# A change to a kernel

A Trainium2 kernel in raw Bass. Each change is traced through the code before it is run; then its result is given, and at the end why.

## The inputs

From the reference program:

~~~python
kernel_name = 'mk_prb_d1_jaxref_r8_58dbd1'
_drawn_inputs = setup_inputs
def setup_inputs(seed: int=0):
    np.random.seed(seed)
    _w = jnp.asarray
    def _L0_attn_setup():
        import jax, jax.numpy as jnp
        import numpy as np
        import math
        H = 16
        EPS = 1e-05
        key = jax.random.key(seed)
        ks = jax.random.split(key, 4)
        B, T, D = (2, 256, 128)
        s = 1.0 / math.sqrt(D)
        return {'x': jax.random.normal(ks[0], (B, T, D), dtype=jnp.float32), 'ln_g': jnp.ones((D,), jnp.float32), 'ln_b': jnp.zeros((D,), jnp.float32), 'Wq': jax.random.normal(ks[1], (D, D), jnp.float32) * s, 'bq': jnp.zeros((D,), jnp.float32), 'Wk': jax.random.normal(ks[2], (D, D), jnp.float32) * s, 'bk': jnp.zeros((D,), jnp.float32), 'Wv': jax.random.normal(ks[3], (D, D), jnp.float32) * s, 'bv': jnp.zeros((D,), jnp.float32)}
    _L0_attn_in = _L0_attn_setup()
    def _L0_ffn_setup():
        import jax, jax.numpy as jnp
        import numpy as np
        B, S, DIM = (2, 256, 128)
        HID = 256
        E, NSH, TOPK = (8, 2, 2)
        def _ffn(x, w1, w2, w3):
            return jax.nn.silu(x @ w1.T) * (x @ w3.T) @ w2.T
        key = jax.random.key(seed)
        ks = jax.random.split(key, 8)
        sc = 0.02
        return {'x': jax.random.normal(ks[0], (B, S, DIM), jnp.float32), 'router_w': jax.random.normal(ks[1], (E, DIM), jnp.float32) * sc, 'expert_bias': jnp.zeros((E,), jnp.float32), 'w1': jax.random.normal(ks[2], (E, HID, DIM), jnp.float32) * sc, 'w3': jax.random.normal(ks[3], (E, HID, DIM), jnp.float32) * sc, 'w2': jax.random.normal(ks[4], (E, DIM, HID), jnp.float32) * sc, 'sw1': jax.random.normal(ks[5], (NSH, HID, DIM), jnp.float32) * sc, 'sw3': jax.random.normal(ks[6], (NSH, HID, DIM), jnp.float32) * sc, 'sw2': jax.random.normal(ks[7], (NSH, DIM, HID), jnp.float32) * sc}
    _L0_ffn_in = _L0_ffn_setup()
    _d = {'L0_attn_x': _L0_attn_in['x'], 'L0_attn_ln_g': _L0_attn_in['ln_g'], 'L0_attn_ln_b': _L0_attn_in['ln_b'], 'L0_attn_Wq': _L0_attn_in['Wq'], 'L0_attn_bq': _L0_attn_in['bq'], 'L0_attn_Wk': _L0_attn_in['Wk'], 'L0_attn_bk': _L0_attn_in['bk'], 'L0_attn_Wv': _L0_attn_in['Wv'], 'L0_attn_bv': _L0_attn_in['bv'], 'L0_ffn_router_w': _L0_ffn_in['router_w'], 'L0_ffn_expert_bias': _L0_ffn_in['expert_bias'], 'L0_ffn_w1': _L0_ffn_in['w1'], 'L0_ffn_w3': _L0_ffn_in['w3'], 'L0_ffn_w2': _L0_ffn_in['w2'], 'L0_ffn_sw1': _L0_ffn_in['sw1'], 'L0_ffn_sw3': _L0_ffn_in['sw3'], 'L0_ffn_sw2': _L0_ffn_in['sw2']}
    _x0 = _d['L0_attn_x']
    _d['L0_attn_x'] = jax.random.normal(jax.random.fold_in(jax.random.key(seed), 1), (16, 512, 128), dtype=_x0.dtype)
    del _x0
    return _d
def setup_inputs(seed=0):
    import zlib
    import numpy as np
    out = dict(_drawn_inputs(seed))
    spreads = {'L0_attn_ln_g': (1.0, 0.6),
     'L0_attn_ln_b': (0.0, 0.391),
     'L0_attn_bq': (0.0, 2.0),
     'L0_attn_bk': (0.0, 2.0),
     'L0_attn_bv': (0.0, 0.401),
     'L0_ffn_expert_bias': (0.0, 0.8)}
    factors = {'L0_ffn_router_w': 8.0,
     'L0_ffn_w1': 8.0,
     'L0_ffn_w3': 8.0,
     'L0_ffn_w2': 8.0,
     'L0_ffn_sw1': 4.926,
     'L0_ffn_sw3': 4.899,
     'L0_ffn_sw2': 4.91}
    for name, (base, spread) in spreads.items():
        noise = np.random.default_rng([zlib.crc32(name.encode()), seed]).standard_normal(out[name].shape)
        drawn = base * np.exp(spread * noise) if base else spread * noise
        out[name] = jnp.asarray(drawn.astype(out[name].dtype))
    for name, factor in factors.items():
        out[name] = (out[name] * factor).astype(out[name].dtype)
    return out
~~~

## The kernel

This version passes the check below. Parts that the changes do not touch are left out, as marked.

~~~python
from contextlib import ExitStack
import concourse.bass as bass
from concourse import mybir
F32 = mybir.dt.float32
F32R = mybir.dt.float32r
U32 = mybir.dt.uint32
ALU = mybir.AluOpType
ACT = mybir.ActivationFunctionType
AX_X = mybir.AxisListType.X
P = 128
EPS = 1e-5
TERMS = 4
# ... lines 13 to 19 left out
TOP_K = 2
BANKS = 3
FAR_BELOW = -3.0e38
def prenorm_attention_moe(nc, x, vecs, wqkv, experts, router, router_bias, rank, tile_no, tri, ident_in, out):
# ... lines 24 to 27 left out
    NB = T // P
    TB = B * NB
    HC = HID // P
    HEADS = 16
    DH = D // HEADS
    GROUPS = HEADS // GROUP
    SCALE = float(DH) ** -0.5
    ROWS = DH * TERMS
    G_ALL = B * GROUPS
    TILES = (TOP_K * B * T + E * (T - 1)) // T
    SPARE = TILES - TOP_K * B
    REGION = B * T + T
    SLOTS = E * REGION + SPARE * T
    assert D == P and ROWS * GROUP == P and T == 512 and B % 2 == 0 and GROUPS == 4 and NB == 4
    assert tile_no.shape[0] >= TILES >= B
    def scratch(name, shape):
        return nc.dram_tensor(name, shape, F32, kind="Internal").ap()
    slots_dram = scratch("slots_dram", [SLOTS, D])
    routed_dram = scratch("routed_dram", [TILES * T, D])
    base_dram = scratch("base_dram", [B, P, NB, D])
    with ExitStack() as outer:
        def keep(name, shape, dt):
            return outer.enter_context(nc.sbuf_tensor(name, shape, dt))
        ident = keep("ident", [P, P], F32)
        xn = keep("xn", [P, TB, D], F32)
        r2 = keep("r2", [P, TB], F32)
        picks = [keep(f"pick{k}", [P, TB], F32) for k in range(TOP_K)]
        slots = [keep(f"slot{k}", [P, TB], U32) for k in range(TOP_K)]
        tile_expert = keep("tile_expert", [P, TILES], U32)
        tile_slot = keep("tile_slot", [P, TILES], U32)
        logits = keep("logits", [P, TB, E], F32)
        rank8 = keep("rank8", [P, E], F32)
        numbers = keep("numbers", [P, TILES], F32)
        before = keep("before", [P, P], F32)
        ones = keep("ones", [P, P], F32)
        zeros = keep("zeros", [P, NB, D], F32)
        shared_w = keep("shared_w", [P, 1, 2, NE - E, 3 * HID], F32R)
        env = locals()
        with nc.sbuf_tensor("xnT", [P, B, T], F32) as xnT:
            route_block(nc, {**env, "xnT": xnT})
            shared_block(nc, {**env, "xnT": xnT})
        routed_block(nc, env)
        attention_block(nc, env)
def attention_block(nc, env):
    vecs, wqkv, out = (env[k] for k in ("vecs", "wqkv", "out"))
    B, T, D, NB, NE, HID, DH, HEADS, GROUPS, ROWS, G_ALL, SCALE = (
        env[k] for k in ("B", "T", "D", "NB", "NE", "HID", "DH", "HEADS", "GROUPS", "ROWS", "G_ALL", "SCALE"))
    routed_dram, base_dram, ident, xn_all, r2_all, picks, slots = (
        env[k] for k in ("routed_dram", "base_dram", "ident", "xn", "r2", "picks", "slots"))
    LAST_PREP = B - 2
    with ExitStack() as ctx:
        def sb(name, shape, dt):
            return ctx.enter_context(nc.sbuf_tensor(name, shape, dt))
        def sem(name):
            return ctx.enter_context(nc.semaphore(name))
        vec = sb("vec", [P, 5], F32)
        bq_scaled = sb("bq_scaled", [P, 1], F32)
        wp_raw = sb("wp_raw", [P, 3, D], F32)
        wp_hi = sb("wp_hi", [P, 3, D], F32R)
        wp_lo = sb("wp_lo", [P, 3, D], F32R)
        xn = sb("xn_tile", [P, 2, NB, D], F32)
        xa = sb("xa", [P, NB, D], F32)
        r2 = sb("r2_tile", [P, NB], F32)
        slot = sb("slot_tile", [P, TOP_K, NB], U32)
        pick = sb("pick_tile", [P, TOP_K, NB], F32)
        routed = sb("routed", [P, TOP_K, NB, D], F32)
        base = sb("base", [P, 2, NB, D], F32)
        total = sb("total", [P, 2, NB, D], F32)
        xaT = sb("xaT", [P, T], F32)
        xaT_hi = sb("xaT_hi", [P, T], F32R)
        xaT_lo = sb("xaT_lo", [P, T], F32R)
        qT = sb("qT", [P, T], F32)
        kT = sb("kT", [P, T], F32)
        vT = sb("vT", [P, T], F32)
        q_terms = sb("q_terms", [P, 2, TERMS, T], F32R)
        k_terms = sb("k_terms", [P, 2, TERMS, T], F32R)
        q_stack = sb("q_stack", [P, GROUPS, GROUP, T], F32R)
        k_stack = sb("k_stack", [P, GROUPS, T], F32R)
        v_one = sb("v_one", [P, 2, NB, HEADS, DH + 1], F32)
        maxima = sb("maxima", [P, 2, GROUP * NB], F32)
        shift = sb("shift", [GROUP * NB, 2, P], F32R)
        probs = sb("probs", [P, PROBS_RING, GROUP, T], F32)
        oT = sb("oT", [P, T], F32)
        recip = sb("recip", [P, NB, GROUP], F32)
        fence = sb("fence", [P, 1], F32)
        attn = sb("attn", [P, 2, NB, D], F32)
        ps_scores = ctx.enter_context(nc.psum_tensor("ps_scores", [P, BANKS, T], F32))
        ps_scoresT = ctx.enter_context(nc.psum_tensor("ps_scoresT", [P, BANKS, T], F32))
        ps_out = ctx.enter_context(nc.psum_tensor("ps_out", [P, T], F32))
        ps_misc = ctx.enter_context(nc.psum_tensor("ps_misc", [P, T], F32))
        params_loaded = sem("params_loaded")
        consts_ready = sem("consts_ready")
        pool_consts = sem("pool_consts")
        dve_cleared = sem("dve_cleared")
        xn_loaded = [sem("xn_loaded0"), sem("xn_loaded1")]
        r2_taken = sem("r2_taken")
        xa_ready = sem("xa_ready")
        picked = sem("picked")
        gathered = [sem("gathered0"), sem("gathered1")]
        base_loaded = [sem("base_loaded0"), sem("base_loaded1")]
        total_step = sem("total_step")
        total_stored = [sem("total_stored0"), sem("total_stored1")]
        misc_filled = sem("misc_filled")
        misc_emptied = sem("misc_emptied")
        xa_hi_ready = sem("xa_hi_ready")
        xa_lo_ready = sem("xa_lo_ready")
        hi_terms = sem("hi_terms")
        lo_terms = sem("lo_terms")
        stacks_loaded = [sem(f"stacks_loaded{g}") for g in range(GROUPS)]
        scores_ready = sem("scores_ready")
        maxima_ready = sem("maxima_ready")
        shift_loaded = sem("shift_loaded")
        scoresT_ready = sem("scoresT_ready")
        probs_ready = sem("probs_ready")
        pv_done = sem("pv_done")
        oT_ready = sem("oT_ready")
        recip_ready = sem("recip_ready")
        PARAM_DMAS = 2
        TOTAL = TOP_K + 3
        USES = 2 * GROUPS + 5
        block = ctx.enter_context(nc.Block())
        LEAD_USES = 10
        LEAD_M = 5
        PREP_BEFORE = (0, 1, 2, 4)
        def misc_before(b, g):
            if not isinstance(b, int):
                return b * USES + (LEAD_USES + 2 * g - 1 + PREP_BEFORE[g])
            G = b * GROUPS + g
            prep = 5 * min(b, LAST_PREP)
            if b < LAST_PREP:
                prep += PREP_BEFORE[g]
            elif b == LAST_PREP:
                prep += 1 if g else 0
            else:
                prep += 1
            return LEAD_USES + max(G - 1, 0) + min(G, G_ALL - 1) + prep
        def use_m(b, g):
            return misc_before(b, g)
        def use_t(b, g):
            last = isinstance(b, int) and b == B - 1 and g == GROUPS - 1
            return misc_before(b, g) + (0 if last else 1)
        def use_prep(b, g, n):
            first = isinstance(b, int) and b == 0 and g == 0
            return misc_before(b, g) + (1 if first else 2) + n
        def use_of(kind, n):
            lead = {"xa": 0, "q": 1, "k": 2, "v": 3, "vt": 4}[kind]
            if isinstance(n, int) and n == 0:
                return lead
            if kind == "vt":
                return use_prep(n - 1, 0, 0)
            if isinstance(n, int) and n == 1:
                return LEAD_M + 1 + lead
            g, k = {"xa": (1, 0), "q": (2, 0), "k": (2, 1), "v": (3, 0)}[kind]
            return use_prep(n - 2, g, k)
        def bank(g, par, k):
            ring = 2 * GROUPS * GROUP * NB
            at = (par * GROUPS + g) * GROUP * NB + k
            if at >= BANKS:
                return at % BANKS, BANKS
            last = max(v for v in range(ring) if v % BANKS == at)
            return at, at + ring - last
        def batches(eng, body):
            body(0, 0)
            body(1, 1)
            with eng.Fori(1, B // 2 - 1) as pair:
                body(pair * 2, 0)
                body(pair * 2 + 1, 1)
            body(B - 2, 0)
# ... lines 196 to 202 left out
        def has_next(b):
            return not isinstance(b, int) or b < B - 1
        def half(b, par):
            return b // 2 if isinstance(b, int) else (b - par) // 2
        @block.sync
        def _(sp):
            def load_xn(n, par):
                if not (isinstance(n, int) and n < 3):
                    sp.wait_ge(xa_ready, n - 1)
                src = xn_all[:, bass.ds(n * NB, NB), :]
                sp.dma_start(xn[:, par], src).then_inc(xn_loaded[par], 16)
            sp.dma_start(vec[:, :], vecs).then_inc(params_loaded, 16)
            sp.dma_start(wp_raw[:, :, :], wqkv).then_inc(params_loaded, 16)
            def load_base(n, par):
                if not (isinstance(n, int) and n < 2):
                    sp.wait_ge(total_step, (n - 1) * TOTAL)
                src = base_dram[n] if isinstance(n, int) else base_dram[bass.ds(n, 1)].rearrange("o p n d -> (o p) n d")
                sp.dma_start(base[:, par], src).then_inc(base_loaded[par], 16)
            def store_total(n, par):
                sp.wait_ge(total_step, n * TOTAL + TOTAL)
                dst = out[n] if isinstance(n, int) else out[bass.ds(n, 1)].rearrange("o t d -> (o t) d")
                sp.dma_start(dst.rearrange("(n p) d -> p n d", p=P), total[:, par]).then_inc(total_stored[par], 16)
            def load_stacks(n, par, g, freed):
                sp.wait_ge(lo_terms, n * 2 + 2)
                if freed is not None:
                    sp.wait_ge(scoresT_ready, freed)
                rows = GROUP * DH
                sp.dma_start(k_stack[:, g, :].bitcast(F32),
                             k_terms[g * rows:(g + 1) * rows, par].bitcast(F32)).then_inc(stacks_loaded[g], 16)
                for j in range(GROUP):
                    h = g * GROUP + j
                    sp.dma_start(q_stack[j * ROWS:(j + 1) * ROWS, g, j, :].bitcast(F32),
                                 q_terms[h * DH:(h + 1) * DH, par].bitcast(F32)).then_inc(stacks_loaded[g], 16)
            def load_shift(g, par, emptied):
                sp.wait_ge(misc_emptied, emptied)
                for j in range(GROUP):
                    row = j * ROWS + SHIFT_SLOT
                    sp.dma_start(q_stack[row:row + 1, g, j, :].bitcast(F32),
                                 shift[j * NB:(j + 1) * NB, par, :].bitcast(F32)).then_inc(shift_loaded, 16)
            load_xn(1, 1)
            load_base(0, 0)
            sp.wait_ge(pool_consts, 1)
            for g in range(GROUPS):
                if g < 2:
                    sp.wait_ge(dve_cleared, g + 1)
                else:
                    sp.wait_ge(pool_consts, g)
                load_stacks(0, 0, g, None)
            load_shift(0, 0, LEAD_M + 1)
            def body(b, par):
                for g in range(GROUPS):
                    G = b * GROUPS + g
                    if g == 0 and prepares(b):
                        load_xn(b + 2, par)
                    if not at_end(b, g):
                        load_shift((g + 1) % GROUPS, (g + 1) % 2, use_m(b, g) + 1)
                    if g == 1 and has_next(b):
                        load_base(b + 1, 1 - par)
                    if g == 2 and not (isinstance(b, int) and b == 0):
                        store_total(b - 1, 1 - par)
                    if has_next(b):
                        load_stacks(b + 1, 1 - par, g, (G + 1) * (GROUP * NB))
            batches(sp, body)
            store_total(B - 1, (B - 1) % 2)
            for stored in total_stored:
                sp.wait_ge(stored, 8 * B)
        @block.gpsimd
        def _(pool):
            def wide(v):
                return v.rearrange("p (n o) -> p n o", o=1).broadcast_to([P, NB, D])
            def take_r2(n):
                pool.tensor_copy(r2[:, :], r2_all[:, bass.ds(n * NB, NB)]).then_inc(r2_taken, 1)
            def scale_xn(n, par):
                pool.wait_ge(r2_taken, n)
                pool.wait_ge(misc_filled, use_of("xa", n - 1) + 1)
                pool.wait_ge(xn_loaded[par], (half(n, par) + par) * 16)
                pool.tensor_tensor(xa[:, :, :], xn[:, par], wide(r2[:, :]), ALU.mult).then_inc(xa_ready, 1)
            def take_picks(n):
                for k in range(TOP_K):
                    pool.tensor_copy(slot[:, k, :], slots[k][:, bass.ds(n * NB, NB)]).then_inc(picked, 1)
# ... lines 283 to 291 stand in the diff
            def add_up(n, par):
                step = n * TOTAL
                for k in range(TOP_K):
                    pool.wait_ge(gathered[k], n * (16 * NB) + 16 * NB)
                    pool.tensor_tensor(routed[:, k], routed[:, k], wide(pick[:, k, :]), ALU.mult).then_inc(total_step, 1)
                pool.wait_ge(base_loaded[par], (half(n, par) + 1) * 16)
                if not (isinstance(n, int) and n < 2):
                    pool.wait_ge(total_stored[par], half(n, par) * 16)
                pool.wait_ge(total_step, step + TOP_K)
                pool.tensor_tensor(total[:, par], routed[:, 0], routed[:, 1], ALU.add).then_inc(total_step, 1)
                pool.wait_ge(total_step, step + (TOP_K + 1))
                pool.tensor_tensor(total[:, par], total[:, par], base[:, par], ALU.add).then_inc(total_step, 1)
                last = misc_before(B - 1, GROUPS - 1) + 2 if isinstance(n, int) and n == B - 1 else use_t(n + 1, 0) + 1
                pool.wait_ge(misc_emptied, last)
                pool.wait_ge(total_step, step + (TOP_K + 2))
                pool.tensor_tensor(total[:, par], total[:, par], attn[:, par], ALU.add).then_inc(total_step, 1)
            def split_xa(n):
                pool.wait_ge(xa_hi_ready, n + 1)
                if not (isinstance(n, int) and n == 0):
                    pool.wait_ge(misc_filled, use_of("v", n - 1) + 1)
                pool.tensor_tensor(xaT_lo[:, :], xaT[:, :], xaT_hi[:, :].bitcast(F32),
                                   ALU.subtract).then_inc(xa_lo_ready, 1)
            def split_qk(n, par):
                pool.wait_ge(hi_terms, n * 2 + 1)
                pool.tensor_tensor(q_terms[:, par, LO_SLOT_Q, :], qT[:, :],
                                   q_terms[:, par, HI_SLOTS_Q[0], :].bitcast(F32), ALU.subtract).then_inc(lo_terms, 1)
                pool.wait_ge(hi_terms, n * 2 + 2)
                pool.tensor_tensor(k_terms[:, par, LO_SLOT_K, :], kT[:, :],
                                   k_terms[:, par, HI_SLOTS_K[0], :].bitcast(F32), ALU.subtract).then_inc(lo_terms, 1)
            pool.tensor_tensor(xa[:, :, :], xn_all[:, 0:NB, :], wide(r2_all[:, 0:NB]), ALU.mult).then_inc(xa_ready, 1)
            pool.memset(fence[:, :], 0.0)
            pool.memset(q_terms[:, :, SHIFT_SLOT, :].bitcast(F32), 0.0)
            pool.memset(k_terms[:, :, SHIFT_SLOT, :].bitcast(F32), 1.0).then_inc(pool_consts, 1)
            for n in range(2):
                if n:
                    take_r2(n)
                    scale_xn(n, n)
                pool.memset(q_stack[:, n + 2].bitcast(F32), 0.0).then_inc(pool_consts, 1)
                split_xa(n)
                if n == 0:
                    pool.wait_ge(pool_consts, 1)
                split_qk(n, n)
            def body(b, par):
                if not (isinstance(b, int) and b == 0):
                    take_picks(b - 1)
                if prepares(b):
                    take_r2(b + 2)
                if not (isinstance(b, int) and b == 0):
                    gather(b - 1)
                if prepares(b):
                    scale_xn(b + 2, par)
                if not (isinstance(b, int) and b == 0):
                    add_up(b - 1, 1 - par)
                if prepares(b):
                    split_xa(b + 2)
                    split_qk(b + 2, par)
            batches(pool, body)
            take_picks(B - 1)
            gather(B - 1)
            add_up(B - 1, (B - 1) % 2)
        @block.tensor
        def _(pe):
            def begin(use):
                if not (isinstance(use, int) and use == 0):
                    pe.wait_ge(misc_emptied, use)
            def turn_blocks(use, src):
                begin(use)
                for t in range(NB):
                    last = pe.transpose(ps_misc[:, t * P:(t + 1) * P], src[:, t, :], ident[:, :])
                last.then_inc(misc_filled, 1)
            def prep(kind, n):
                use = use_of(kind, n)
                if kind == "xa":
                    pe.wait_ge(xa_ready, n + 1)
                    turn_blocks(use, xa)
                elif kind == "vt":
                    pe.wait_ge(misc_emptied, use_of("v", n) + 1)
                    turn_blocks(use, vT[:, :].rearrange("p (n q) -> p n q", q=P))
                else:
                    w = "qkv".index(kind)
# ... lines 372 to 421 left out
            def body(b, par):
                for g in range(GROUPS):
# ... lines 424 to 429 left out
                    for m in range(NB):
# ... lines 431 to 436 left out
                        elif not at_start(b, g):
# ... lines 438 to 452 left out
        def _(act):
            act.wait_ge(params_loaded, 16 * PARAM_DMAS)
            def empty(kind, n):
# ... lines 456 to 462 left out
                elif kind == "q":
# ... lines 464 to 466 left out
                elif kind == "k":
# ... lines 468 to 509 left out
        def _(dve):
# ... lines 511 to 515 left out
            dve.tensor_scalar(bq_scaled[:, :], vec[:, 2:3], SCALE, None, ALU.mult)
# ... lines 517 to 536 left out
            def make_shift(use, par):
                dve.wait_ge(misc_filled, use + 1)
                dve.tensor_scalar(shift[:, par, :], ps_misc[0:GROUP * NB, 0:P], -1.0, None,
                                  ALU.mult).then_inc(misc_emptied, 1)
            def finish_output(use, G, g, par, b_before=None):
# ... lines 542 to 551 left out
                dve.tensor_tensor(dst, o[:, :, :, 0:DH], rb, ALU.mult).then_inc(misc_emptied, 1)
# ... lines 553 to 588 left out
def route_block(nc, env):
    x, router, router_bias, rank, tile_no, tri, ident_in = (
        env[k] for k in ("x", "router", "router_bias", "rank", "tile_no", "tri", "ident_in"))
    B, T, D, NB, TB, E, TILES = (env[k] for k in ("B", "T", "D", "NB", "TB", "E", "TILES"))
    slots_dram, ident, xn, r2, logits_all, rank8, numbers, before, ones, zeros, SPARE, SLOTS = (
        env[k] for k in ("slots_dram", "ident", "xn", "r2", "logits", "rank8", "numbers", "before", "ones", "zeros",
                         "SPARE", "SLOTS"))
# ... lines 596 to 600 left out
    with ExitStack() as ctx:
        def sb(name, shape, dt=F32):
            return ctx.enter_context(nc.sbuf_tensor(name, shape, dt))
# ... lines 604 to 723 left out
        def _(dve):
# ... lines 725 to 743 left out
            def coefficients(c):
# ... lines 745 to 747 left out
                dve.scalar_tensor_tensor(out=bias, in0=mean, scalar=-1.0, in1=r,
                                         op0=ALU.mult, op1=ALU.mult).then_inc(coef_step, 1)
                dve.wait_ge(coef_step, done + 3)
                dve.tensor_tensor(vr, var, r, ALU.mult).then_inc(coef_step, 1)
                dve.wait_ge(coef_step, done + 4)
                dve.tensor_tensor(vrr, vr, r, ALU.mult).then_inc(coef_step, 1)
                dve.wait_ge(coef_step, done + 5)
                dve.tensor_scalar(ve2, vrr, EPS, None, ALU.add).then_inc(coef_step, 1)
            def normalise(n):
                dve.wait_ge(coef_step, n // CHUNK * COEF + 3)
                for t in range(n * NB, n * NB + NB // 2):
                    dve.tensor_scalar(xn[:, t, :], xn[:, t, :], coef[:, 1, t:t + 1], coef[:, 2, t:t + 1],
                                      ALU.mult, ALU.add).then_inc(normed[0], 1)
# ... lines 761 to 791 left out
def shared_block(nc, env):
    B, T, D, NB, TB, E, TILES, REGION = (env[k] for k in ("B", "T", "D", "NB", "TB", "E", "TILES", "REGION"))
# ... lines 794 to 808 left out
    with ExitStack() as ctx:
        def sb(name, shape, dt=F32):
            return ctx.enter_context(nc.sbuf_tensor(name, shape, dt))
# ... lines 812 to 820 left out
        slots = [sb(f"slot_in{k}", [P, TB], U32) for k in range(TOP_K)]
        moved = [sb(f"moved{k}", [P, TB]) for k in range(TOP_K)]
# ... lines 823 to 842 left out
        def begin_vector(dve):
            dve.tensor_scalar(region[:, :], rank8[:, :], float(-REGION), float(E * REGION),
                              ALU.mult, ALU.add).then_inc(region_ready, 1)
        def pick(dve, c, part):
# ... lines 847 to 851 left out
            if part == 0:
# ... lines 853 to 858 left out
                dve.tensor_tensor(y1, q1, rank, ALU.mult).then_inc(step, 1)
            elif part == 1:
# ... lines 861 to 865 left out
                dve.scalar_tensor_tensor(out=rs, in0=s1, scalar=FAR_BELOW, in1=lg,
                                         op0=ALU.mult, op1=ALU.add).then_inc(step, 1)
            elif part == 2:
# ... lines 869 to 873 left out
                dve.tensor_tensor(y2, q2, rank, ALU.mult).then_inc(step, 1)
            elif part == 3:
# ... lines 876 to 881 left out
            elif part == 4:
                dve.wait_ge(step, at + BOTH)
                for e in range(E):
                    start = upto[:, c * CB - 1, e:e + 1] if c else 0.0
                    dve.tensor_tensor_scan(up[:, :, e], ones[:, 0:CB], bo[:, :, e], start,
                                           ALU.mult, ALU.add).then_inc(step, 1)
                dve.wait_ge(step, at + (BOTH + E))
                dve.tensor_tensor(ea, up, bo, ALU.subtract).then_inc(step, 1)
            elif part == 7:
# ... lines 891 to 895 left out
                dve.tensor_tensor(o1, pl, s1, ALU.mult).then_inc(step, 1)
                dve.tensor_tensor(o2, pl, s2, ALU.mult).then_inc(step, 1)
# ... lines 898 to 903 left out
        def table(dve, part):
            at = TABLE
            if part == 0:
                dve.wait_ge(placed, CHUNKS + 1)
                dve.tensor_scalar(count[:, :], totals, 1.0 / T, None, ALU.mult).then_inc(step, 1)
# ... lines 909 to 916 left out
            elif part == 1:
                dve.wait_ge(step, at + 4)
                dve.tensor_tensor_scan(tiles_upto[:, :], ones[:, 0:E], tiles[:, :], 0.0,
                                       ALU.mult, ALU.add).then_inc(step, 1)
                dve.tensor_scalar(slots_over[:, :], tiles[:, :], float(-T), float(REGION),
                                  ALU.mult, ALU.add).then_inc(step, 1)
# ... lines 923 to 925 left out
            elif part == 2:
                dve.wait_ge(step, at + 7)
                dve.tensor_reduce(expert_no[:, :], past[:, :, :], AX_X, ALU.add).then_inc(step, 1)
                dve.tensor_tensor(past_slots[:, :, :], past[:, :, :], by_expert(slots_over[:, :], TILES),
                                  ALU.mult).then_inc(step, 1)
                dve.wait_ge(step, at + 9)
                dve.tensor_reduce(shift_of[:, :], past_slots[:, :, :], AX_X, ALU.add).then_inc(step, 1)
            elif part == 3:
                dve.wait_ge(step, at + 10)
                dve.tensor_scalar(tile_expert[:, :], expert_no[:, :], float(E - 1), None, ALU.min).then_inc(step, 1)
                dve.scalar_tensor_tensor(out=tile_slot[:, :], in0=numbers[:, :], scalar=float(T), in1=shift_of[:, :],
                                         op0=ALU.mult, op1=ALU.add).then_inc(step, 1)
                dve.tensor_tensor(diff[:, :], m2[:, :], m1[:, :], ALU.subtract).then_inc(step, 1)
        def rows_of_outputs(dve, part):
            at = TABLE + 13
            if part == 0:
                dve.wait_ge(step, at)
                dve.scalar_tensor_tensor(out=moved_by[:, :], in0=tiles_upto[:, :], scalar=float(T), in1=slots_over[:, :],
                                         op0=ALU.mult, op1=ALU.add).then_inc(step, 1)
                dve.wait_ge(step, at + 1)
                dve.tensor_tensor(moved_by[:, :], moved_by[:, :], region[:, :], ALU.subtract).then_inc(step, 1)
            elif part == 1:
                dve.wait_ge(step, at + 2)
                dve.tensor_tensor(slot1[:, :, :], sel1[:, :, :], by_expert(moved_by[:, :], TB), ALU.mult).then_inc(step, 1)
                dve.tensor_tensor(slot2[:, :, :], sel2[:, :, :], by_expert(moved_by[:, :], TB), ALU.mult).then_inc(step, 1)
            elif part == 2:
# ... lines 952 to 954 left out
            elif part == 3:
# ... lines 956 to 959 left out
        def while_vector(dve, n, u):
# ... lines 961 to 974 left out
            elif 4 <= part < 8:
# ... lines 976 to 1002 left out
        def scatter(pool, scattered):
            for c in range(CHUNKS):
                pool.wait_ge(step, (c + 1) * STEPS)
                for t in range(c * CB, (c + 1) * CB):
                    for k in range(TOP_K):
# ... lines 1008 to 1011 left out
            pool.wait_ge(scattered, 16 * TOP_K * TB)
# ... lines 1013 to 1015 left out
        def end_vector(dve):
# ... lines 1017 to 1021 left out
            dve.tensor_tensor(picks[1][:, :], e_diff[:, :], picks[0][:, :], ALU.mult).then_inc(weight_step, 1)
# ... lines 1023 to 1042 left out
def feed_forward(nc, env, name, rounds, per_round, tokens, result, residual=None, meanwhile=None, by_tile=False,
                 lead=None, turned=False):
    T, D, NB, E, HID, HC = (env[k] for k in ("T", "D", "NB", "E", "HID", "HC"))
# ... lines 1046 to 1054 left out
    with ExitStack() as ctx:
        def sb(label, shape, dt):
            return ctx.enter_context(nc.sbuf_tensor(f"{name}_{label}", shape, dt))
# ... lines 1058 to 1273 left out
        def _(dve):
# ... lines 1275 to 1278 left out
            def multiply(n, q, u):
# ... lines 1280 to 1285 left out
                dve.tensor_tensor(prod[:, r, :], ps_h3[:, u % 2, :], gate[:, r, :], ALU.mult).then_inc(prod_ready, 1)
# ... lines 1287 to 1356 left out
~~~

## The check

Each version is built for the chip and then run in the instruction-level simulator with its race detector on. The run must end, and the outputs must be finite and agree with the reference within bounds. A version can fail by a data race, a semaphore race, a deadlock, NaN or inf, wrong values, a read of memory that it has not written, or a refusal by the build. The simulator fills memory that was never written with NaN and refuses most reads of bytes that still belong to an earlier tile. The race detector takes semaphore waits and drains, with what follows from them, as order. Queue order serves between TensorE's matmuls and transposes, except in the row-tile case below; on another engine it does not order a compute instruction's write after an earlier compute instruction's read, whatever the distance. It also counts as data races, when nothing orders them, two engines on one PSUM bank and 32-partition quadrant, reads included; two matmuls from different row tiles of one tiling mode into one bank and quadrant; and two Pool instructions in which different Q7 cores both read or both write the same 16 partitions, the cores being counted from each operand's start partition. A wait on an engine's compute instruction covers its earlier compute instructions. Most reads of SBUF or PSUM bytes last written under another tensor's name are refused, padding included.

## Change 1, to the kernel above

~~~diff
--- before.py
+++ after.py
@@ -283,9 +283,13 @@
                     pool.tensor_copy(pick[:, k, :], picks[k][:, bass.ds(n * NB, NB)]).then_inc(picked, 1)
             def gather(n):
                 pool.wait_ge(picked, n * (2 * TOP_K) + 2 * TOP_K)
-                pool.tensor_tensor(fence[:, :], fence[:, :], fence[:, :], ALU.mult)
                 for k in range(TOP_K):
                     for t in range(NB):
+                        if t:
+                            pool.wait_ge(gathered[k], n * (16 * NB) + 16 * t)
+                        elif k:
+                            pool.wait_ge(gathered[k - 1], n * (16 * NB) + 16 * NB)
+                        pool.tensor_tensor(fence[:, :], fence[:, :], fence[:, :], ALU.mult)
                         pool.indirect_dma_start(routed[:, k, t, :], None, routed_dram,
                                                 bass.IndirectOffsetOnAxis(ap=slot[:, k, t:t + 1], axis=0)
                                                 ).then_inc(gathered[k], 16)
~~~

### Trace

1. There is one hunk, in `gather`. It removes the single `pool.tensor_tensor(fence[:, :], fence[:, :], fence[:, :], ALU.mult)` that followed the wait on `picked`. Inside the `k`, `t` loops it adds:
   - a wait on `gathered[k]` at `n*64 + 16*t` for `t > 0`;
   - a wait on `gathered[k - 1]` at `n*64 + 64` for `k = 1`, `t = 0`;
   - a fence multiply before each of the eight indirect DMAs.
   It touches `fence` [P, 1], `gathered0`, `gathered1` and the timing of the writes into `routed`.

2. Waits, first trip, n = 0. For k = 0, t = 0 only `picked >= 4` applies. The first DMA takes `gathered[0]` to 16, then the waits are 16, 32 and 48, and the last DMA brings 64. For k = 1, t = 0 the wait is `gathered[0] >= 64`, which four DMAs make. Then `gathered[1]` is waited at 16, 32 and 48. `add_up(0)` waits for 64 on both. Every value is reached by DMAs already issued.

3. Middle trip, n = 5. The base is 320, and the waits on `gathered[0]` are 336, 352 and 368; k = 1 begins at 384. Each call adds 64 per semaphore, so the base matches. The last call, n = 15, starts at 960 and ends at 1024. In the loop `n` is an expression, and the existing wait `n * (16 * NB) + 16 * NB` has the same form.

4. Can two increments meet one of these waits? Only one gather DMA is now in flight at a time. At `gathered[0] >= 16` the next DMA has not been issued, so the full 16 belongs to the first. This is stricter than the passing version, and no semaphore race follows.

5. Can it hang? The gather needs `slot`, covered by `picked`, and `routed_dram`, written in an earlier block. Neither depends on a later Pool instruction. PE, ACT and SP wait longer for `xa_ready` and `lo_terms`, but none of their work is needed by a gather DMA. This closes without a cycle.

6. Does a gather overwrite `routed` while it is read? `add_up(n-1)` ends with waits up to `total_step >= step + 4`, past both multiplies and the addition that reads `routed`. The new code leaves these alone. `slot` is rewritten by `take_picks(n+1)` only after `add_up(n)` waited for all gathers.

7. Operands and contents: `fence` is fp32 in SBUF, legal for Pool, and is set by `pool.memset(fence[:, :], 0.0)`. Zero times zero stays zero. The later `pool_consts` increment and the wait `pool.wait_ge(pool_consts, 1)` cover that memset before any gather. Each core touches its own 16 partitions in every fence, so no cross-core overlap appears.

8. Fence against fence across calls: the last fence of `gather(n-1)` is followed in the queue by `routed` multiplies with `total_step` increments, and `add_up` waits for those. A wait on an engine's compute instruction covers its earlier compute instructions, so the first fence of `gather(n)` is ordered.

9. Fence against fence inside one call: fence 1 reads and writes `fence` without an increment. Then comes a DMA, the wait `gathered[0] >= 16`, and fence 2, which writes `fence` again. Queue order alone does not order a write after an earlier read on Pool. Does the DMA's completion cover fence 1? The DMA is itself a Pool instruction, queued after fence 1; its descriptors are generated on the Q7 cores, and the Trainium skill's DMA page, "DMA: Bandwidth & Descriptors", describes this software generation. The skill's GPSIMD reference says that Pool's instructions reach each core through a queue, each core taking the next after finishing its share. Cores 0 and 1 therefore generate after their own fence share. The other cores are not shown to have finished theirs when the DMA lands, although each core's own share stays in order.

10. The point turns on whether a wait met by a Pool-issued DMA counts as a wait on a Pool instruction and so covers the fence in front. The check's rule, that a wait on an engine's compute instruction covers its earlier compute instructions, reads in favour of that if the software DMA is taken as an instruction of Pool. Between any two fences of one call such a DMA and its full wait do stand, k = 0 to k = 1 included. Nothing printed shows a case that settles it.

11. Weighing: counts, values, space and progress close. The riskiest access is the rewrite of `fence` by the next multiply, held only by `pool.wait_ge(gathered[k], n * (16 * NB) + 16 * t)` on the DMA queued behind the previous fence. If that is not accepted, a data race on `fence` is the first failure. The forecast leans narrowly to a pass.

Verdict before the run: it passes the check (chance of passing: 56 in 100).

### Result

The version failed with a data race.

~~~text
RaceCondition: Single-core race (core 0)
READ(fence) without proper synchronization with prior op WRITE(fence) which is Pool instruction #209, but this READ is only synchronized with Pool instructions through #207.
Prior Instruction I-6460 :  PL TensorTensor wait:S[picked]>=4 out=[dt.float32@fence_set:[[1, 128], [1, 1]]] in=[dt.float32@fence_set:[[1, 128], [1, 1]], dt.float32@fence_set:[[1, 128], [1, 1]]] op=AluOpType.mult 
Current Instruction I-6465 :  PL TensorTensor wait:S[gathered0]>=16 out=[dt.float32@fence_set:[[1, 128], [1, 1]]] in=[dt.float32@fence_set:[[1, 128], [1, 1]], dt.float32@fence_set:[[1, 128], [1, 1]]] op=AluOpType.mult 
~~~

## Trying a fix

Step 9 found this fault, and step 11 named it: the current multiply waits for `gathered0` >= 16, yet this orders it only through Pool #207, while #209 is the earlier multiply on `fence`. A repair needs order or disjoint bytes; eight columns keep every fence multiply and add no count.

~~~diff
--- before.py
+++ after.py
@@ -110,5 +110,5 @@
         oT = sb("oT", [P, T], F32)
         recip = sb("recip", [P, NB, GROUP], F32)
-        fence = sb("fence", [P, 1], F32)
+        fence = sb("fence", [P, TOP_K * NB], F32)
         attn = sb("attn", [P, 2, NB, D], F32)
         ps_scores = ctx.enter_context(nc.psum_tensor("ps_scores", [P, BANKS, T], F32))
@@ -290,5 +290,6 @@
                         elif k:
                             pool.wait_ge(gathered[k - 1], n * (16 * NB) + 16 * NB)
-                        pool.tensor_tensor(fence[:, :], fence[:, :], fence[:, :], ALU.mult)
+                        col = fence[:, k * NB + t:k * NB + t + 1]
+                        pool.tensor_tensor(col, col, col, ALU.mult)
                         pool.indirect_dma_start(routed[:, k, t, :], None, routed_dram,
                                                 bass.IndirectOffsetOnAxis(ap=slot[:, k, t:t + 1], axis=0)
~~~

The eight multiplies of one call now touch disjoint columns. Between calls, the `total_step` waits in `add_up` cover the earlier ones, and the `pool_consts` wait covers the widened memset. No semaphore count changes, and `fence` grows by only 28 bytes per partition. The remaining risks are a use of `fence` in a left-out line, the space total, or a fault in the DMA waits that the first race hid; all look small. Chance of passing: 90 in 100.

The patched version passed the check.

The run confirms that separate columns remove the race on `fence`, and that the widened tensor and the new DMA waits pass the check; the patched version was not run on a chip. This cures the fault without new order. All eight multiplies and each added wait of the change stay, and the price is 28 bytes per partition. The other printed use of `fence` is the memset, which covers the new columns, so no other printed place needs mending.

## Why change 1 failed

The rule that decides the case is the check's own: a wait on an engine's compute instruction covers that engine's earlier compute instructions. The run shows that the completion increment of a Pool-issued indirect DMA does not count as such a wait for the Pool compute instruction queued in front of it.

Before the change a call had one fence multiply. Between it and the next call's stood the `total_step` waits of `add_up`, which are on later Pool compute instructions and so covered it.

The harm on a chip is unclear. Both multiplies start at partition 0, so each Q7 core reads only its own partitions, and it takes the next instruction after finishing its share of the last, as step 9 says; no wrong read on a chip is shown. The value is 0.0 times 0.0 and reaches no output.

The trace in hindsight. Steps 9 and 10 reached the right pair of multiplies and then let the suspicion go. Step 9 asked "Does the DMA's completion cover fence 1?" and step 10 answered that the check's rule "reads in favour of that if the software DMA is taken as an instruction of Pool". That was assumed. A DMA's increment is posted by the SDMA engines when data lands, as the Trainium skill's page "DMA: Bandwidth & Descriptors" describes, so it is not an increment of a Pool compute instruction. The printed multiply has no `.then_inc`, and within a call the only wait before the next one is on `gathered[k]`, or on `gathered[k - 1]` where `k` changes.

Step 9 also named only the write after an earlier read, while the reported pair is a read after a write. Step 10's "Nothing printed shows a case that settles it" left the question open, and the forecast still leaned to a pass. The counts in steps 2 and 3 and the order across calls in step 8 hold: the patched version keeps both as they were, and it passed.

To carry over. When two compute instructions of one engine other than TensorE touch the same bytes and at least one writes them, look between them for a drain, or for a wait, direct or through another engine's waits, on the earlier one or on a later compute instruction of that engine. A wait on the completion of a DMA queued behind the earlier one does not by itself order it for the checker. Where no value has to pass between the two, disjoint bytes also serve.
